# Sandwich attention and FFN kernel: first x tiles kept in their residual buffers, PSUM evacuations balanced by load, prefetches and weight conversions rescheduled

A Trainium2 kernel in raw Bass for eight cores, reviewed for correctness before it was run.

## The reference

~~~python
import numpy as np
import jax
import jax.numpy as jnp
def _softmax(x, axis=-1):
    return jax.nn.softmax(x, axis=axis)
def _gelu(x):
    return jax.nn.gelu(x, approximate=True)
def _silu(x):
    return jax.nn.silu(x)
def _sigmoid(x):
    return jax.nn.sigmoid(x)
def _layernorm(x, axis=-1, eps=1e-5):
    m = jnp.mean(x, axis=axis, keepdims=True)
    v = jnp.var(x, axis=axis, keepdims=True)
    return (x - m) / jnp.sqrt(v + eps)
def _scatter_add(tgt, idx, src, axis=0):
    return tgt.at[idx].add(src)
def _segment_sum(src, seg, n):
    return jax.ops.segment_sum(src, seg, n)
kernel_name = 'mk_sandwich_d1_jaxref_1024_491c61'
def setup_inputs(seed: int = 0):
    np.random.seed(seed)
    _w = jnp.asarray
    def _L0_attn_setup():
        import jax, jax.numpy as jnp
        import numpy as np
        HEADS = 8
        K_SIZE = 64
        key = jax.random.key(seed)
        k1, k2, k3, k4 = jax.random.split(key, 4)
        B, C, D = (4, 2048, 1024)
        return {'x': jax.random.normal(k1, (B, C, D), dtype=jnp.float32), 'Mq': jax.random.normal(k2, (D, HEADS * K_SIZE), dtype=jnp.float32) * 0.02, 'Mk': jax.random.normal(k3, (D, HEADS * K_SIZE), dtype=jnp.float32) * 0.02, 'Mv': jax.random.normal(k4, (D, 1024), dtype=jnp.float32) * 0.02}
    _L0_attn_in = _L0_attn_setup()
    def _L0_ffn_setup():
        import jax, jax.numpy as jnp
        import numpy as np
        DIM = 1024
        HIDDEN = 3072
        SCALE = 1.0 / 127.0
        def _dequant(w_int, dtype):
            return w_int.astype(dtype) * jnp.asarray(SCALE, dtype)
        key = jax.random.key(seed)
        k_x, k_g, k_u, k_d = jax.random.split(key, 4)
        x = jax.random.normal(k_x, (4, 2048, DIM), dtype=jnp.float32)
        w_gate = jax.random.randint(k_g, (HIDDEN, DIM), -127, 128, dtype=jnp.int32)
        w_up = jax.random.randint(k_u, (HIDDEN, DIM), -127, 128, dtype=jnp.int32)
        w_down = jax.random.randint(k_d, (DIM, HIDDEN), -127, 128, dtype=jnp.int32)
        return {'x': x, 'w_gate': w_gate, 'w_up': w_up, 'w_down': w_down}
    _L0_ffn_in = _L0_ffn_setup()
    _d = {
        "L0_attn_x": _L0_attn_in["x"],
        "L0_attn_Mq": _L0_attn_in["Mq"],
        "L0_attn_Mk": _L0_attn_in["Mk"],
        "L0_attn_Mv": _L0_attn_in["Mv"],
        "L0_ffn_w_gate": _L0_ffn_in["w_gate"],
        "L0_ffn_w_up": _L0_ffn_in["w_up"],
        "L0_ffn_w_down": _L0_ffn_in["w_down"],
    }
    _x0 = _d["L0_attn_x"]
    _d["L0_attn_x"] = jax.random.normal(jax.random.fold_in(jax.random.key(seed), 1), (16, 2048, 1024), dtype=_x0.dtype)
    del _x0
    return _d
def reference(L0_attn_x, L0_attn_Mq, L0_attn_Mk, L0_attn_Mv, L0_ffn_w_gate, L0_ffn_w_up, L0_ffn_w_down):
    def _L0_attn_ref(x, Mq, Mk, Mv):
        import jax, jax.numpy as jnp
        import numpy as np
        HEADS = 8
        K_SIZE = 64
        B, C, _ = x.shape
        H, K = (HEADS, K_SIZE)
        V = Mv.shape[1] // H
        q = (x @ Mq).reshape(B, H, C, K)
        k = (x @ Mk).reshape(B, H, C, K)
        v = (x @ Mv).reshape(B, H, C, V)
        scores = jnp.einsum('bhqk,bhck->bhqc', q, k).reshape(B * H, C, C)
        att = jax.nn.softmax(scores / jnp.sqrt(jnp.float32(K)), axis=1)
        att4 = att.reshape(B, C, H, C)
        out = jnp.einsum('bqhc,bhcd->bqhd', att4, v)
        return out.reshape(B, C, H * V)
    def _L0_ffn_ref(x, w_gate, w_up, w_down):
        import jax, jax.numpy as jnp
        import numpy as np
        DIM = 1024
        HIDDEN = 3072
        SCALE = 1.0 / 127.0
        def _dequant(w_int, dtype):
            return w_int.astype(dtype) * jnp.asarray(SCALE, dtype)
        wg = _dequant(w_gate, x.dtype)
        wu = _dequant(w_up, x.dtype)
        wd = _dequant(w_down, x.dtype)
        gate = jnp.einsum('bsd,hd->bsh', x, wg)
        up = jnp.einsum('bsd,hd->bsh', x, wu)
        h = jax.nn.silu(gate) * up
        return jnp.einsum('bsh,dh->bsd', h, wd)
    x = L0_attn_x
    x = x + _layernorm(_L0_attn_ref(_layernorm(x, axis=-1), L0_attn_Mq, L0_attn_Mk, L0_attn_Mv), axis=-1)
    x = x + _layernorm(_L0_ffn_ref(_layernorm(x, axis=-1), L0_ffn_w_gate, L0_ffn_w_up, L0_ffn_w_down), axis=-1)
    return x
~~~

## The kernel before

This version passed the check below.

~~~python
import numpy as np
from contextlib import ExitStack
import concourse.bass as bass
import concourse.mybir as mybir
from concourse.bass_utils import run_bass_kernel_spmd
from concourse.alu_op_type import AluOpType
F32 = mybir.dt.float32
BF16 = mybir.dt.bfloat16
I32 = mybir.dt.int32
AF = mybir.ActivationFunctionType
AL = AluOpType
NB = 2
D = 1024
HID = 3072
NHT = 24
EPS = 1e-5
EPS4 = 1e-5 * (254.0 * 127.0 * 127.0) ** 2
NBLK = 8
NKT = 256
LEAD = 9.0
QUIET = 5
MM = 0.216
SPACE = 3.0
ROW = 1088
class Program:
    ENGINES = ("tensor", "scalar", "vector", "gpsimd", "sync")
    def __init__(self, nc, es):
        self.nc, self.es = nc, es
        self.h, self.count = {}, {}
        self.ops = {e: [] for e in self.ENGINES}
        self.now, self.pending, self.order = 0.0, [], 0
        self.beside = lambda share: None
        for e in ("tensor", "scalar", "vector", "gpsimd"):
            self.sem("c_" + e)
    def sem(self, name):
        self.h[name] = self.es.enter_context(self.nc.semaphore(name))
        self.count[name] = 0
        return name
    def put(self, eng, fn, waits, inc=None, amt=1):
        self.ops[eng].append(([w for w in waits if w is not None], fn, inc, amt))
        if inc is None:
            return None
        self.count[inc] += amt
        return (inc, self.count[inc])
    def act(self, fn, *waits):
        return self.put("scalar", fn, waits, "c_scalar")
    def dve(self, fn, *waits):
        return self.put("vector", fn, waits, "c_vector")
    def pool(self, fn, *waits):
        return self.put("gpsimd", fn, waits, "c_gpsimd")
    def mm(self, out, lhsT, rhs, start, stop, waits=(), done=False):
        return self.put(
            "tensor", lambda t: t.matmul(out, lhsT, rhs, start=start, stop=stop),
            waits, "c_tensor" if done else None)
    def dma(self, eng, dst, src, sem, *waits):
        return self.put(eng, lambda e: e.dma_start(dst, src), waits, sem, 16)
    def flip(self, dst, src, sem, *waits):
        return self.put("sync", lambda e: e.dma_start_transpose(dst, src), waits, sem, 16)
    def later(self, delay, fn):
        self.order += 1
        self.pending.append((self.now + delay, self.order, fn))
    def tick(self, cost):
        self.now += cost
        while True:
            due = sorted(p for p in self.pending if p[0] <= self.now)
            if not due:
                return
            self.pending.remove(due[0])
            due[0][2]()
    def spent(self, cost, share):
        self.tick(cost)
        self.beside(share)
    def drain(self):
        while self.pending:
            self.tick(1.0)
    def flush(self):
        with self.nc.Block("main") as block:
            for name in self.ENGINES:
                def body(eng, ops=self.ops[name]):
                    seen = {}
                    for waits, fn, inc, amt in ops:
                        for s, v in waits:
                            if seen.get(s, 0) < v:
                                seen[s] = v
                                eng.wait_ge(self.h[s], v)
                        if fn is None:
                            continue
                        made = fn(eng)
                        if inc is not None:
                            made.then_inc(self.h[inc], amt)
                getattr(block, name)(body)
def build():
    nc = bass.Bass("TRN2", target_bir_lowering=False, dynamic_dma_scratch_size=16384)
    x_hbm = nc.dram_tensor("x", [NB, 2048, D], F32, kind="ExternalInput").ap()
    mq_hbm = nc.dram_tensor("mq", [D, 512], F32, kind="ExternalInput").ap()
    mk_hbm = nc.dram_tensor("mk", [D, 512], F32, kind="ExternalInput").ap()
    mv_hbm = nc.dram_tensor("mv", [D, D], F32, kind="ExternalInput").ap()
    gu_hbm = nc.dram_tensor("gu", [NHT, 128, 2048], I32, kind="ExternalInput").ap()
    wd_hbm = nc.dram_tensor("wd", [NHT, 128, 1024], I32, kind="ExternalInput").ap()
    out_hbm = nc.dram_tensor("out", [NB, 2048, D], F32, kind="ExternalOutput").ap()
    gu_bf = nc.dram_tensor("gu_bf", [NHT, 128, 2, ROW], BF16, kind="Internal").ap()
    qk_d = nc.dram_tensor("qk_d", [16, 128, 2048], BF16, kind="Internal").ap()
    v_d = nc.dram_tensor("v_d", [NB * 16, 128, 1024], BF16, kind="Internal").ap()
    es = ExitStack()
    P = Program(nc, es)
    def sb(name, shape, dt, scope=es):
        return scope.enter_context(nc.sbuf_tensor(name, shape, dt))
    def pt(name, shape, dt):
        return es.enter_context(nc.psum_tensor(name, shape, dt))
    q_xl = [P.sem(f"q_xl{i}") for i in range(4)]
    q_w = [P.sem(f"q_w{i}") for i in range(5)]
    q_qks = [P.sem(f"q_qks{i}") for i in range(NBLK)]
    q_vs = [P.sem(f"q_vs{i}") for i in range(4)]
    q_x1a = [P.sem(f"q_x1a{i}") for i in range(4)]
    q_qk = [P.sem(f"q_qk{i}") for i in range(2)]
    q_v = [P.sem(f"q_v{i}") for i in range(12)]
    q_x1 = [P.sem(f"q_x1{i}") for i in range(8)]
    q_x2T = [P.sem(f"q_x2T{i}") for i in range(8)]
    q_conv = [P.sem(f"q_conv{i}") for i in range(NHT)]
    q_wgu = [P.sem(f"q_wgu{i}") for i in range(4)]
    q_wd = P.sem("q_wd")
    q_out = [P.sem(f"q_out{i}") for i in range(8)]
    mhalf = sb("mhalf", [128, 2], F32)
    ident = sb("ident", [128, 128], BF16)
    warm = sb("warm", [128, 1], F32)
    bnB = sb("bnB", [128, 96], F32)
    mvB = sb("mvB", [128, 16], F32)
    vfB = sb("vfB", [128, 8], F32)
    rsB = sb("rsB", [128, 8], F32)
    nbB = sb("nbB", [128, 8], F32)
    bnC = sb("bnC", [128, 24], F32)
    mvC = sb("mvC", [128, 4], F32)
    vfC = sb("vfC", [128, 2], F32)
    rsC = sb("rsC", [128, 2], F32)
    nbC = sb("nbC", [128, 2], F32)
    accx = sb("accx", [128, 16], F32)
    rsx = sb("rsx", [128, 16], F32)
    E = sb("E", [128, 10 * 1024], BF16)
    vt = [sb(f"vt{i}", [128, 512], BF16) for i in range(12)]
    qk = [sb(f"qk{i}", [128, 3072], BF16) for i in range(2)]
    x1 = [sb(f"x1_{i}", [128, 1024], F32) for i in range(4)]
    y2 = [sb(f"y2_{i}", [128, 1024], F32) for i in range(3)]
    x2 = [sb(f"x2_{i}", [128, 1024], BF16) for i in range(2)]
    x2T = [sb("x2T0", [128, 8 * 512], BF16)]
    ramp = ExitStack()
    io_p = sb("io_p", [128, 128], F32, ramp)
    io_c = sb("io_c", [128, 128], F32, ramp)
    bnA = sb("bnA", [128, 48], F32, ramp)
    mvA = sb("mvA", [128, 8], F32, ramp)
    vfA = sb("vfA", [128, 4], F32, ramp)
    rsA = sb("rsA", [128, 4], F32, ramp)
    nbA = sb("nbA", [128, 4], F32, ramp)
    xl = [sb(f"xl{i}", [128, 1024], F32, ramp) for i in range(4)]
    xn = [sb(f"xn{i}", [128, 1024], BF16, ramp) for i in range(4)]
    wq = sb("wq", [128, 8 * 512], BF16, ramp)
    wk = sb("wk", [128, 8 * 512], BF16, ramp)
    wv = sb("wv", [128, 8 * 1024], BF16, ramp)
    xnT = [sb(f"xnT{i}", [128, 8 * 512], BF16, ramp) for i in range(2)]
    vst = [sb(f"vst{i}", [128, 4096], BF16, ramp) for i in range(4)]
    qst = [sb(f"qst{i}", [128, 2048], BF16, ramp) for i in range(2)]
    kst = [sb(f"kst{i}", [128, 2048], BF16, ramp) for i in range(2)]
    ramp.close()
    th = sb("th", [128, 512], F32)
    wgu = [sb(f"wgu{i}", [128, 2048], BF16) for i in range(4)]
    hT = sb("hT", [128, NHT * 512], BF16)
    wd = sb("wd_sb", [128, NHT * 1024], BF16)
    y4 = [sb(f"y4_{i}", [128, 1024], F32) for i in range(2)]
    x1 += [sb(f"x1_{i}", [128, 1024], F32) for i in range(4, 8)]
    x2T += [sb("x2T1", [128, 8 * 512], BF16)]
    def turned(name):
        with ExitStack() as early:
            return [early.enter_context(nc.psum_tensor(f"{name}{i}", [128, 1024], BF16)) for i in range(2)]
    O = [pt(f"O{i}", [128, 512], F32) for i in range(2)]
    tpF = turned("tpF")
    F = [pt(f"F{i}", [128, 512], F32) for i in range(2)]
    tp = turned("tp")
    S = pt("S", [128, 2048], F32)
    const_done = P.dve(lambda v: v.memset(mhalf[:, :], -0.5))
    P.pool(lambda g: g.iota(io_p[:, :], pattern=[[0, 128]], base=0, channel_multiplier=1,
                            allow_small_or_imprecise_dtypes=True))
    io_done = P.pool(lambda g: g.iota(io_c[:, :], pattern=[[1, 128]], base=0, channel_multiplier=0,
                                      allow_small_or_imprecise_dtypes=True))
    ident_done = P.dve(lambda v: v.tensor_tensor(ident[:, :], io_p[:, :], io_c[:, :], AL.is_equal), io_done)
    P.act(lambda a: a.activation(warm[:, :], mhalf[:, 0:1], AF.Identity, bias=mhalf[:, 1:2],
                                 scale=mhalf[:, 0:1]), const_done)
    def ln_stats(src, bn, mv, vf, rs, s, eps, *waits):
        P.dve(lambda v: v.bn_stats(bn[:, 12 * s:12 * s + 6], src[:, 0:512]), *waits)
        t = P.dve(lambda v: v.bn_stats(bn[:, 12 * s + 6:12 * s + 12], src[:, 512:1024]))
        return ln_rstd(bn, mv, vf, rs, s, eps, t)
    def ln_rstd(bn, mv, vf, rs, s, eps, t):
        t = P.dve(lambda v: v.bn_aggr(mv[:, 2 * s:2 * s + 2], bn[:, 12 * s:12 * s + 12]), t)
        t = P.dve(lambda v: v.tensor_scalar(
            vf[:, s:s + 1], mv[:, 2 * s + 1:2 * s + 2], eps, None, AL.add), t)
        return P.pool(lambda g: g.tensor_tensor(
            rs[:, s:s + 1], vf[:, s:s + 1], mhalf[:, 0:1], AL.pow), t, const_done)
    def ln_apply(dst, src, mv, rs, s, *waits):
        return P.dve(lambda v: v.tensor_scalar(
            dst[:, :], src[:, :], mv[:, 2 * s:2 * s + 1], rs[:, s:s + 1],
            AL.subtract, AL.mult), *waits)
    def ln_shift(mv, rs, nb, s, ready):
        return P.pool(lambda g: g.tensor_scalar(
            nb[:, s:s + 1], mv[:, 2 * s:2 * s + 1], rs[:, s:s + 1], -1.0, AL.mult, AL.mult), ready)
    def ln_scale(dst, y, rs, nb, s, *waits):
        return P.act(lambda a: a.activation(dst[:, :], y[:, :], AF.Identity, bias=nb[:, s:s + 1],
                                            scale=rs[:, s:s + 1]), *waits)
    def add_tile(xt, y, *waits):
        return P.dve(lambda v: v.tensor_tensor(xt[:, :], xt[:, :], y[:, :], AL.add), *waits)
    xl_tok, xl_free, xn_tok, xn_read, xnT_tok, tp_free, proj_done = {}, {}, {}, {}, {}, {}, {}
    def load_x(T, *waits):
        xl_tok[T] = P.dma("sync" if T < 8 else "scalar", xl[T % 4][:, :],
                          x_hbm[T // 16, 128 * (T % 16):128 * (T % 16 + 1), :],
                          q_xl[T % 4], *waits)
    def ln1(T):
        s = T % 4
        ready = ln_stats(xl[s], bnA, mvA, vfA, rsA, s, EPS, xl_tok[T])
        busy = xn_read[T - 4] if T >= 4 else None
        ready = ln_shift(mvA, rsA, nbA, s, ready)
        def finish():
            t = xl_free[T] = xn_tok[T] = ln_scale(xn[s], xl[s], rsA, nbA, s, ready, busy)
            if T + 4 < 32:
                load_x(T + 4, t, w_tok["k0"])
        P.later(2.2, finish)
    def xnT_part(T):
        return bass.AP(xnT[T // 4 % 2], 128 * (T % 4), [[4096, 128], [512, 8], [1, 128]])
    def turn(T):
        dst = xnT_part(T)
        if T < 20:
            bank, free = tp[T % 2], tp_free.get(T - 2)
        else:
            name, _ = next_bank(narrow)
            bank, free = tpF[int(name[1])], bank_free[name]
        for dt in range(8):
            first = [xn_tok[T], free, ident_done] if dt == 0 else ()
            done = P.put("tensor", lambda e, dt=dt: e.transpose(
                bank[:, 128 * dt:128 * (dt + 1)], xn[T % 4][:, 128 * dt:128 * (dt + 1)],
                ident[:, :]), first, "c_tensor" if dt == 7 else None)
        xn_read[T] = done
        over = proj_done[T // 4 - 2] if T >= 8 else None
        if T in (0, 1, 2, 3, 4, 6) or T >= 20 and T % 2:
            t = P.dve(lambda v: v.tensor_copy(dst, bank[:, :]), done, over)
        else:
            t = P.act(lambda a: a.copy(dst, bank[:, :]), done, over)
        xnT_tok[T] = t
        if T < 20:
            tp_free[T] = t
        else:
            bank_free[name] = t
    evac_n = [0]
    def evac(dst, bank, done, *waits):
        evac_n[0] += 1
        if evac_n[0] % 2:
            return P.dve(lambda v: v.tensor_copy(dst, bank), done, *waits)
        return P.act(lambda a: a.copy(dst, bank), done, *waits)
    bank_free = {}
    qk_stored, v_stored, v_ev = {}, {}, {}
    wide = [(f"{n}{i}", t[i][:, :]) for n, t in (("O", O), ("F", F)) for i in range(2)]
    narrow = wide[2:]
    rotation = [0]
    def next_bank(banks):
        rotation[0] += 1
        return banks[rotation[0] % len(banks)]
    def proj_units(blk, banks):
        par, pair = blk % 2, blk // 2
        xT = xnT[par]
        qk_ev = {}
        def group(lhs, rhs, ready):
            name, ap = next_bank(banks)
            done = None
            for dt in range(8):
                first = [bank_free.get(name), *ready] if dt == 0 else ()
                done = P.mm(ap, lhs(dt), rhs(dt), dt == 0, dt == 7, first, done=dt == 7)
                if dt == 3:
                    P.spent(4 * MM, 0.5)
            return name, ap, done
        def qk_unit(which, i):
            w, st = (wq, qst[par]) if which == 0 else (wk, kst[par])
            ready = [*w_ready[which], *(xnT_tok[4 * blk + j] for j in range(4))]
            name, ap, done = group(lambda dt: w[:, 512 * dt + 128 * i:512 * dt + 128 * (i + 1)],
                                   lambda dt: xT[:, 512 * dt:512 * (dt + 1)], ready)
            dst = bass.AP(st, 256 * i, [[2048, 128], [1024, 2], [1, 256]])
            prev = [qk_stored[blk - 2]] if blk >= 2 else []
            qk_ev[i] = bank_free[name] = evac(dst, ap, done, *prev)
            if i == 3:
                qk_store(which)
        def keys_at_once():
            ready = [xnT_tok[4 * blk + j] for j in range(4)]
            four, done = [next_bank(banks) for i in range(4)], []
            for dt in range(8):
                for i, (name, ap) in enumerate(four):
                    first = [bank_free.get(name), *ready, *w_ready[1][:1]] if dt == 0 else \
                        w_ready[1][1:] if dt == 4 else ()
                    tok = P.mm(ap, wk[:, 512 * dt + 128 * i:512 * dt + 128 * (i + 1)],
                               xT[:, 512 * dt:512 * (dt + 1)], dt == 0, dt == 7, first, done=dt == 7)
                    done.append(tok)
                P.spent(4 * MM, 0.5)
            for i, (name, ap) in enumerate(four):
                dst = bass.AP(kst[par], 256 * i, [[2048, 128], [1024, 2], [1, 256]])
                qk_ev[i] = bank_free[name] = evac(dst, ap, done[28 + i])
            qk_store(1)
        def narrow_unit(which, i, g):
            w, st = (wq, qst[par]) if which == 0 else (wk, kst[par])
            name, ap = next_bank(banks)
            for dt in range(8):
                first = [bank_free.get(name), *w_ready[which],
                         *(xnT_tok[4 * blk + 2 * g + j] for j in range(2))] if dt == 0 else ()
                done = P.mm(ap[:, 0:256], w[:, 512 * dt + 128 * i:512 * dt + 128 * (i + 1)],
                            xT[:, 512 * dt + 256 * g:512 * dt + 256 * (g + 1)], dt == 0, dt == 7, first,
                            done=dt == 7)
            P.spent(4 * MM, 0.5)
            qk_ev[g, i] = bank_free[name] = evac(
                st[:, 1024 * g + 256 * i:1024 * g + 256 * (i + 1)], ap[:, 0:256], done)
            if g and i == 3:
                qk_store(which, [qk_ev[a, n] for a in range(2) for n in range(4)])
        def qk_store(which, ev=None):
            st, ev = (qst, kst)[which][par], ev or [qk_ev[n] for n in range(4)]
            row = 2 * blk * 128 * 2048 + 1024 * which
            def store():
                qk_stored[blk] = P.dma(
                    "scalar", bass.AP(qk_d.tensor, row, [[2048, 128], [128 * 2048, 2], [1, 1024]]),
                    bass.AP(st, 0, [[2048, 128], [1024, 2], [1, 1024]]), q_qks[blk], *ev)
            P.later(1.4, store)
        def v_unit(j, c2):
            ready = [w_tok[f"v{c2}"], xnT_tok[4 * blk + j]]
            name, ap, done = group(lambda dt: xT[:, 512 * dt + 128 * j:512 * dt + 128 * (j + 1)],
                                   lambda dt: wv[:, 1024 * dt + 512 * c2:1024 * dt + 512 * (c2 + 1)],
                                   ready)
            if j == 3 and c2 == 1:
                proj_done[blk] = done
            half, hh = j % 2, j // 2
            st = vst[2 * (pair % 2) + half]
            dst = bass.AP(st, 2048 * c2 + 256 * par + 128 * hh, [[4096, 128], [512, 4], [1, 128]])
            v_ev[blk, j, c2] = bank_free[name] = evac(dst, ap, done, v_stored.get((pair - 2, half)))
            if par and hh == 1 and c2 == 1:
                b, ev = pair // 2, [v_ev[2 * pair + p, half + 2 * a, c]
                                    for p in range(2) for a in range(2) for c in range(2)]
                def store():
                    v_stored[pair, half] = P.dma(
                        "scalar" if pair % 2 == 0 else "sync",
                        bass.AP(v_d.tensor, (16 * b + half) * 131072 + 512 * (pair % 2),
                                [[1024, 128], [2 * 131072, 8], [1, 512]]),
                        bass.AP(st, 0, [[4096, 128], [512, 8], [1, 512]]), q_vs[2 * (pair % 2) + half], *ev)
                if pair % 2:
                    store()
                else:
                    P.later(1.4, store)
        units = [lambda w=w, i=i: qk_unit(w, i) for w in range(2) for i in range(4)]
        units += [lambda j=j, c=c: v_unit(j, c) for j in range(4) for c in range(2)]
        if blk == 0:
            units[4:8] = [keys_at_once]
        if blk == 1:
            units[0:8] = [lambda w=w, i=i, g=g: narrow_unit(w, i, g)
                          for g in range(2) for w in range(2) for i in range(4)]
        return units
    qk_tok, v_tok, exp_tok, rs_tok, vs_tok, av_tok = {}, {}, {}, {}, {}, {}
    s_done, x1_tok, x1_out, y2_tok = {}, {}, {}, {}
    x2T_tok, s_at, o_free = {}, [0.0], []
    def load_qk(G):
        buf, ready = qk[G % 2], [qk_stored[G // 2], s_done.get(16 * (G - 2) + 15)]
        P.dma("sync", buf[:, 0:2048], qk_d[G, :, :], q_qk[G % 2], *ready)
        for lo in (0, 64):
            qk_tok[G] = P.dma("sync", buf[lo:lo + 64, 2048:3072], qk_d[G, 64 - lo:128 - lo, 1024:2048],
                              q_qk[G % 2], *ready)
    def v_slot(K, c):
        return 6 * c + K % 6
    def load_v(K, c):
        b, t, i = K // 128, K % 16, v_slot(K, c)
        v_tok[K, c] = P.dma("sync", vt[i][:, :], v_d[16 * b + t, :, 512 * c:512 * (c + 1)], q_v[i],
                            v_stored[2 * b + c, t % 2], av_tok[K - 6, c] if K >= 6 else None)
    def load_x1(n):
        x1_tok[n] = P.dma("scalar" if n < 4 else "sync", x1[n % 8][:, :],
                          x_hbm[n // 16, 128 * (n % 16):128 * (n % 16 + 1), :],
                          q_x1a[n] if n < 4 else q_x1[n % 8],
                          x1_out[n - 8] if n >= 8 else None, *(ramp_idle if 4 <= n < 8 else ()))
    def s_unit(K):
        G, t = K // 16, K % 16
        s_at[0] = P.now
        if t == 0 and G + 1 < 16:
            load_qk(G + 1)
        if t == 12:
            load_x1(2 * G)
            load_x1(2 * G + 1)
        buf = qk[G % 2]
        m, half = t // 2, t % 2
        own, other = (1024, 2048) if m % 2 == 0 else (2048, 1024)
        col = 256 * (m // 2) + 128 * half
        for c in range(2):
            waits = [exp_tok.get(K - 1), qk_tok[G], *s_first] if c == 0 else ()
            P.mm(S[:, 1024 * c:1024 * c + 512], buf[0:64, own + col:own + col + 128],
                 buf[0:64, 512 * c:512 * (c + 1)], True, True, waits)
            done = P.mm(S[:, 1024 * c + 512:1024 * c + 1024], buf[64:128, other + col:other + col + 128],
                        buf[64:128, 512 * c:512 * (c + 1)], True, True, done=c == 1)
        s_first.clear()
        s_done[K] = done
        to = bass.AP(E, 1024 * (K % 4), [[10240, 128], [1024 * (4 + K % 6 - K % 4), 2], [1, 1024]])
        exp_tok[K] = P.act(
            lambda s: s.activation(to, S[:, :], AF.Exp, scale=0.125, accum_out=accx[:, K % 16:K % 16 + 1]),
            done, av_tok[K - 4, 0] if K >= 4 else None, av_tok[K - 6, 1] if K >= 6 else None)
        P.later((9.0, 9.0, 6.5, 3.6)[K % 4], lambda: v_scale(K, 0))
        P.later((20.0, 15.5, 14.0, 11.0)[K % 4], lambda: v_scale(K, 1))
    def v_scale(K, c):
        if (K, c) in vs_tok:
            return
        r, v_ = rsx[:, K % 16:K % 16 + 1], vt[v_slot(K, c)]
        if c == 0:
            rs_tok[K] = P.dve(lambda v: v.reciprocal(r, accx[:, K % 16:K % 16 + 1]), exp_tok[K])
        vs_tok[K, c] = P.dve(lambda v: v.tensor_scalar(v_[:, :], v_[:, :], r, None, AL.mult),
                             rs_tok[K], v_tok[K, c])
    def av_unit(K, c):
        v_scale(K, c)
        v_, j = vt[v_slot(K, c)], K % 4
        base = 1024 * (4 + K % 6 if c else K % 4)
        for h in range(4):
            col = base + 512 * (h % 2) + 256 * (h // 2)
            for d in range(2):
                waits = []
                if h == 0 and d == 0:
                    waits = [vs_tok[K, c]] + (o_free if j == 0 else [])
                tok = P.mm(O[d][:, 128 * h:128 * (h + 1)], E[:, col + 128 * d:col + 128 * (d + 1)],
                           v_[:, 128 * h:128 * (h + 1)], j == 0 and h == 0, j == 3 and h == 3,
                           waits, done=h == 3 and d == 1)
        av_tok[K, c] = tok
        if K + 6 < NKT:
            load_v(K + 6, c)
        if j == 3:
            unload(K // 4, c, tok)
    def unload(Q, c, done):
        G, u = Q // 4, 2 * (Q // 4) + c
        y = y2[u % 3]
        ev = []
        for d in range(2):
            part = y[:, 512 * d:512 * (d + 1)]
            if Q % 4:
                t = P.dve(lambda v, d=d, part=part: v.tensor_tensor(part, part, O[d][:, :], AL.add),
                          done, y2_tok[u, d])
            elif d == 0:
                t = P.act(lambda a, d=d, part=part: a.copy(part, O[d][:, :]), done, y2_tok.get((u - 3, d)))
            else:
                t = P.dve(lambda v, d=d, part=part: v.tensor_copy(part, O[d][:, :]), done,
                          y2_tok.get((u - 3, d)))
            y2_tok[u, d] = t
            ev.append(t)
        o_free[:] = ev
        if Q % 4 == 3:
            P.later(1.5, lambda: half_stats(G, c, 0))
            if G == 1:
                P.later(4.1, lambda: half_stats(G, c, 1))
            else:
                hooks[side_at[0] + 4] = lambda: P.later(1.5, lambda: half_stats(G, c, 1))
    def half_stats(G, c, d):
        u, s = 2 * G + c, 2 * (G % 2) + d
        o, y = 12 * s + 6 * c, y2[u % 3]
        t = P.dve(lambda v: v.bn_stats(bnB[:, o:o + 6], y[:, 512 * d:512 * (d + 1)]), y2_tok[u, d])
        if c:
            ln2(G, d, t)
    def ln2(G, d, stats):
        blk, n, s = G // 2, 2 * G + d, 2 * (G % 2) + d
        xt, jj = x1[n % 8], 2 * (G % 2) + d
        shift = ln_shift(mvB, rsB, nbB, s, ln_rstd(bnB, mvB, vfB, rsB, s, EPS, stats))
        halves = [y2[(2 * G + c) % 3][:, 512 * d:512 * (d + 1)] for c in range(2)]
        def scale():
            t = [P.act(lambda e, part=part: e.activation(
                part, part, AF.Identity, bias=nbB[:, s:s + 1], scale=rsB[:, s:s + 1]), shift)
                for part in halves]
            P.later(1.3, lambda: residual(t))
        def residual(scaled):
            for c in range(2):
                t = y2_tok[2 * G + c, d] = P.dve(lambda v, c=c: v.tensor_tensor(
                    xt[:, 512 * c:512 * (c + 1)], xt[:, 512 * c:512 * (c + 1)], halves[c], AL.add),
                    scaled[c], x1_tok[n])
            P.later(4.0, lambda: stats3(t))
        def stats3(t):
            ready = ln_stats(xt, bnB, mvB, vfB, rsB, 4 + s, EPS, t)
            P.later(4.0, lambda: flip(ready))
        def flip(ready):
            t = ln_apply(x2[d], xt, mvB, rsB, 4 + s, ready, x2T_tok.get(n - 2))
            dst = bass.AP(x2T[blk % 2], 128 * jj, [[4096, 128], [512, 8], [1, 128]])
            x2T_tok[n] = P.flip(dst, x2[d][:, :], q_x2T[4 * (blk % 2) + jj], t,
                                *([up_done[blk - 2]] if blk >= 2 else ramp_idle if blk else ()))
        P.later(2.2, scale)
    up_done = {}
    wgu_tok, wgu_read, th_read, gu_free, ln4_done = {}, {}, {}, {}, {}
    def load_wgu(i):
        ht = i % NHT
        wgu_tok[i] = P.dma("sync", bass.AP(wgu[i % 4], 0, [[2048, 128], [1024, 2], [1, 1024]]),
                           gu_bf[ht, :, :, 0:1024], q_wgu[i % 4],
                           conv_tok[ht], *([wgu_read[i - 4]] if i >= 4 else xl_idle))
    def gate_unit(n, ht):
        i = NHT * n + ht
        w, xT = wgu[i % 4], x2T[n % 2]
        for dt in range(8):
            first = [wgu_tok[i], bank_free.get("F0"),
                     *(x2T_tok[4 * n + j] for j in range(4))] if dt == 0 else ()
            done = P.mm(F[0][:, :], w[:, 128 * dt:128 * (dt + 1)], xT[:, 512 * dt:512 * (dt + 1)],
                        dt == 0, dt == 7, first, done=dt == 7)
            if dt == 3:
                P.spent(4 * MM, 0.5)
        t_ = th
        tanh = P.act(lambda s: s.activation(t_[:, :], F[0][:, :], AF.Tanh, scale=1.0 / 254.0),
                     done, th_read[i - 1] if i else None, *(() if i else th_idle))
        def finish():
            bank_free["F0"] = gated[i] = P.dve(lambda v: v.scalar_tensor_tensor(
                t_[:, :], t_[:, :], 1.0, F[0][:, :], AL.add, AL.mult), tanh)
        P.later(0.7, finish)
    gated = {}
    def up_unit(n, ht):
        i = NHT * n + ht
        w, xT, t_ = wgu[i % 4], x2T[n % 2], th
        for dt in range(8):
            first = [bank_free.get("F1")] if dt == 0 else ()
            done = P.mm(F[1][:, :], w[:, 1024 + 128 * dt:1024 + 128 * (dt + 1)],
                        xT[:, 512 * dt:512 * (dt + 1)], dt == 0, dt == 7, first, done=dt == 7)
            if dt == 3:
                P.spent(4 * MM, 0.5)
        wgu_read[i] = done
        if ht == NHT - 1:
            up_done[n] = done
        if i + 4 < NHT * NBLK:
            load_wgu(i + 4)
        dst = hT[:, 512 * ht:512 * (ht + 1)]
        bank_free["F1"] = th_read[i] = h_done[i] = P.dve(
            lambda v: v.tensor_tensor(dst, t_[:, :], F[1][:, :], AL.mult), done, gated[i],
            *(hT_idle if i < NHT else ()))
    h_done = {}
    def down_unit(n, j, part):
        half = part // 2
        for ht in range(12 * (part % 2), 12 * (part % 2) + 12):
            first = []
            if ht == 0:
                first = [bank_free[f"F{half}"], h_done[NHT * n + NHT - 2], *wd_tok]
            elif ht == NHT - 1:
                first = [h_done[NHT * n + NHT - 1]]
            tok = P.mm(F[half][:, :], hT[:, 512 * ht + 128 * j:512 * ht + 128 * (j + 1)],
                       wd[:, 1024 * ht + 512 * half:1024 * ht + 512 * (half + 1)],
                       ht == 0, ht == NHT - 1, first, done=ht == NHT - 1)
            if ht % 12 == 5:
                P.spent(6 * MM, 0.5)
        if part % 2:
            half_out(n, j, half, tok)
    def half_out(n, j, half, done):
        m = 4 * n + j
        y, s = y4[m % 2], m % 2
        busy, lo = ln4_done.get(m - 2), 512 * half
        if m == 4 * NBLK - 1:
            return last_half(half, done)
        if half == 0:
            t = P.act(lambda a: a.copy(y[:, 0:512], F[0][:, :]), done, busy)
        else:
            t = P.dve(lambda v: v.tensor_copy(y[:, 512:1024], F[1][:, :]), done, busy)
        bank_free[f"F{half}"] = t
        def stats():
            o = 12 * s + 6 * half
            b = P.dve(lambda v: v.bn_stats(bnC[:, o:o + 6], y[:, lo:lo + 512]), t)
            if half:
                b = P.dve(lambda v: v.bn_aggr(mvC[:, 2 * s:2 * s + 2], bnC[:, 12 * s:12 * s + 12]), b)
                b = P.dve(lambda v: v.tensor_scalar(
                    vfC[:, s:s + 1], mvC[:, 2 * s + 1:2 * s + 2], EPS4, None, AL.add), b)
                b = P.pool(lambda g: g.tensor_tensor(
                    rsC[:, s:s + 1], vfC[:, s:s + 1], mhalf[:, 0:1], AL.pow), b, const_done)
                b = ln_shift(mvC, rsC, nbC, s, b)
                P.later(2.5, lambda: scale(b))
        def scale(ready):
            t = ln_scale(y, y, rsC, nbC, s, ready)
            P.later(1.2, lambda: residual(t))
        def residual(t):
            ln4_done[m] = add_tile(x1[m % 8], y, t)
            P.later(1.0, store)
        def store():
            x1_out[m] = P.dma("sync", out_hbm[m // 16, 128 * (m % 16):128 * (m % 16 + 1), :],
                              x1[m % 8][:, :], q_out[m % 8], ln4_done[m])
        P.later(0.8, stats)
    def last_half(half, done):
        m = 4 * NBLK - 1
        s, xt, y = m % 2, x1[m % 8], y4[m % 2]
        o = 12 * s + 6 * half
        b = P.dve(lambda v: v.bn_stats(bnC[:, o:o + 6], F[half][:, :]), done)
        if not half:
            return
        b = P.dve(lambda v: v.bn_aggr(mvC[:, 2 * s:2 * s + 2], bnC[:, 12 * s:12 * s + 12]), b)
        b = P.dve(lambda v: v.tensor_scalar(
            vfC[:, s:s + 1], mvC[:, 2 * s + 1:2 * s + 2], EPS4, None, AL.add), b)
        b = P.pool(lambda g: g.tensor_tensor(
            rsC[:, s:s + 1], vfC[:, s:s + 1], mhalf[:, 0:1], AL.pow), b, const_done)
        shift = ln_shift(mvC, rsC, nbC, s, b)
        busy = ln4_done[m - 2]
        right = P.dve(lambda v: v.tensor_scalar(
            y[:, 512:1024], F[1][:, :], mvC[:, 2 * s:2 * s + 1], rsC[:, s:s + 1],
            AL.subtract, AL.mult), b, busy)
        left = P.act(lambda a: a.activation(y[:, 0:512], F[0][:, :], AF.Identity, bias=nbC[:, s:s + 1],
                                            scale=rsC[:, s:s + 1]), shift, busy)
        for h, t in ((1, right), (0, left)):
            lo = 512 * h
            t = P.dve(lambda v, lo=lo: v.tensor_tensor(
                xt[:, lo:lo + 512], xt[:, lo:lo + 512], y[:, lo:lo + 512], AL.add), t)
            P.dma("sync", out_hbm[m // 16, 128 * (m % 16):128 * (m % 16 + 1), lo:lo + 512],
                  xt[:, lo:lo + 512], q_out[m % 8], t)
    side = []
    for K in range(NKT + 3):
        side.append(("s", K, 0) if K < NKT else None)
        Q, c = ((K // 4, 0), (K // 4 - 1, 0), (K // 4 - 1, 1), (K // 4 - 1, 1))[(K + 1) % 4]
        lo = 4 * Q + 2 * (K % 4 in (0, 2))
        side += [("av", lo, c), ("av", lo + 1, c)] if Q >= 0 else [None, None]
        side.append(None)
    side_at, hooks = [0], {}
    side += [None] * 4
    def run_side(upto):
        while side_at[0] < min(upto, len(side)):
            unit = side[side_at[0]]
            if unit and unit[0] == "s":
                if P.now - s_at[0] < SPACE and upto - side_at[0] < 6:
                    return
                s_unit(unit[1])
                P.tick(0.64)
            elif unit:
                av_unit(*unit[1:])
                P.tick(0.45)
            side_at[0] += 1
            if side_at[0] in hooks:
                hooks.pop(side_at[0])()
    w_tok, conv_tok, wd_tok, s_first = {}, {}, [], []
    for T in range(4):
        load_x(T)
    def load_w(name, q, w, src, cols, rows, part, *waits):
        lo, n = rows
        at, width = part
        w_tok[name] = P.dma(
            "gpsimd", bass.AP(w, lo * cols + at, [[8 * cols, 128], [cols, n], [1, width]]),
            bass.AP(src.tensor, 128 * lo * cols + at, [[cols, 128], [128 * cols, n], [1, width]]),
            q_w[q], *waits)
    load_w("q", 0, wq, mq_hbm, 512, (0, 8), (0, 512), xl_tok[0])
    ln1(0)
    load_w("k0", 1, wk, mk_hbm, 512, (0, 4), (0, 512))
    P.tick(1.75)
    ln1(1)
    load_w("k1", 2, wk, mk_hbm, 512, (4, 4), (0, 512))
    P.tick(1.75)
    w_ready = [[w_tok["q"]], [w_tok["k0"], w_tok["k1"]]]
    ln1(2)
    turn(0)
    ln1(3)
    P.tick(1.75)
    turn(1)
    P.tick(1.75)
    turn(2)
    P.tick(1.75)
    turn(3)
    def convert(c, *waits):
        conv_tok[c] = P.dma(
            "gpsimd", bass.AP(gu_bf.tensor, c * 256 * ROW, [[2 * ROW, 128], [ROW, 2], [1, 1024]]),
            bass.AP(gu_hbm.tensor, c * 262144, [[2048, 128], [1024, 2], [1, 1024]]), q_conv[c], *waits)
    u0, u1 = proj_units(0, wide), proj_units(1, wide)
    for unit in u0[0:4]:
        unit()
        P.tick(4 * MM)
    ln1(4)
    ln1(5)
    load_w("v0", 3, wv, mv_hbm, 1024, (0, 8), (0, 512))
    u0[4]()
    turn(4)
    turn(5)
    ln1(6)
    ln1(7)
    load_w("v1", 4, wv, mv_hbm, 1024, (0, 8), (512, 512))
    for unit in u1[0:8]:
        unit()
    turn(6)
    turn(7)
    for unit in u1[8:16]:
        unit()
    first = u0[5::2] + u0[6::2] + u1[16::2] + u1[17::2]
    rest = [u for blk in (2, 3) for u in proj_units(blk, wide)]
    norm_at = {17: 8, 18: 9, 19: 10, 20: 11,
               25: 12, 26: 13, 27: 14, 28: 15, 34: 16, 36: 17, 38: 18, 40: 19}
    turn_at = {24: 8, 25: 9, 26: 10, 27: 11, 33: 12, 34: 13, 35: 14, 36: 15, 49: 16, 51: 17, 53: 18, 55: 19}
    early_conv = {22 + 5 * c: c for c in range(8)}
    later_conv = {(4 + u // 16, u % 16): 8 + c for c, u in enumerate(4 + 7 * c // 2 for c in range(16))}
    for u, unit in enumerate(first + rest, 16):
        if u in turn_at:
            turn(turn_at[u])
        if u in norm_at:
            ln1(norm_at[u])
        unit()
        if u in early_conv:
            convert(early_conv[u], ("c_tensor", P.count["c_tensor"]))
        P.tick(4 * MM)
    o_free += [bank_free["O0"], bank_free["O1"]]
    s_first += [tp_free[18], tp_free[19]]
    load_qk(0)
    for K in range(6):
        for c in range(2):
            load_v(K, c)
    main = [0.0]
    def beside_proj(share):
        main[0] += share
        if main[0] > QUIET:
            run_side(int(4 * (32 + LEAD) * (main[0] - QUIET) / (64 - QUIET)))
    P.beside = beside_proj
    for blk in range(4, 8):
        for u, unit in enumerate(proj_units(blk, narrow)):
            if blk < 7 and u in (0, 2, 4, 6):
                ln1(4 * (blk + 1) + u // 2)
            if blk < 7 and u in (5, 8, 11, 14):
                turn(4 * (blk + 1) + u // 3 - 1)
            unit()
            if (blk, u) in later_conv:
                convert(later_conv[blk, u], ("c_tensor", P.count["c_tensor"]))
            if blk == 7 and u in (3, 6, 9, 12):
                xl_idle = [*(xl_free[T] for T in range(28, 32)), xn_read[28]]
                load_wgu(u // 3 - 1)
            P.spent(4 * MM, 0.5)
    th_idle = [xl_free[T] for T in range(28, 32)]
    hT_idle = [proj_done[7], *(xn_read[T] for T in range(28, 32))]
    ramp_idle = [proj_done[7], qk_stored[6], qk_stored[7], *(v_stored[p, h] for p in (2, 3) for h in range(2))]
    def load_wd(c, *waits):
        src = bass.AP(wd_hbm.tensor, 2 * c * 131072, [[1024, 128], [131072, 2], [1, 1024]])
        dst = bass.AP(wd, 2 * c * 1024, [[NHT * 1024, 128], [1024, 2], [1, 1024]])
        wd_tok[:] = [P.dma("gpsimd", dst, src, q_wd, *ramp_idle, *waits)]
    first_block = {}
    for c in range(12):
        first_block[6 + 4 * c // 3] = lambda *w, c=c: load_wd(c, *w)
    UNITS = 2 * NHT + 16
    main = [0.0]
    def beside_ffn(share):
        main[0] += share
        run_side(int(4 * (32 * (1 + main[0] / UNITS) + LEAD)))
    P.beside = beside_ffn
    for n in range(NBLK):
        for ht in range(NHT):
            for unit in (gate_unit, up_unit):
                unit(n, ht)
                P.spent(4 * MM, 0.5)
            if n == 0 and ht in first_block:
                first_block[ht](("c_tensor", P.count["c_tensor"]))
        for j in range(4):
            for part in range(4):
                down_unit(n, j, part)
                P.spent(6 * MM, 0.5)
    P.drain()
    for i in range(8):
        P.put("sync", None, [(q_out[i], P.count[q_out[i]])])
    P.flush()
    es.close()
    return nc
_CACHE = {}
def kernel(L0_attn_x, L0_attn_Mq, L0_attn_Mk, L0_attn_Mv,
           L0_ffn_w_gate, L0_ffn_w_up, L0_ffn_w_down):
    x = np.ascontiguousarray(np.asarray(L0_attn_x, dtype=np.float32))
    mq = np.ascontiguousarray(np.asarray(L0_attn_Mq, dtype=np.float32))
    mk = np.ascontiguousarray(np.asarray(L0_attn_Mk, dtype=np.float32))
    mv = np.ascontiguousarray(np.asarray(L0_attn_Mv, dtype=np.float32))
    wg = np.asarray(L0_ffn_w_gate, dtype=np.int32).reshape(NHT, 128, 8, 128)
    wu = np.asarray(L0_ffn_w_up, dtype=np.int32).reshape(NHT, 128, 8, 128)
    gu = np.ascontiguousarray(np.stack([wg, wu], axis=1).transpose(0, 4, 1, 3, 2)).reshape(NHT, 128, 2048)
    wd = np.asarray(L0_ffn_w_down, dtype=np.int32).reshape(D, NHT, 128)
    wd = np.ascontiguousarray(wd.transpose(1, 2, 0))
    if "nc" not in _CACHE:
        _CACHE["nc"] = build()
    nc = _CACHE["nc"]
    in_maps = []
    for c in range(8):
        in_maps.append({
            "x": x[NB * c:NB * (c + 1)],
            "mq": mq, "mk": mk, "mv": mv, "gu": gu, "wd": wd,
        })
    res = run_bass_kernel_spmd(nc, in_maps, core_ids=list(range(8)))
    return np.concatenate([r["out"] for r in res.results], axis=0)
~~~

## The change

The first four tiles of x are loaded once into their residual buffers `x1[0..3]` and normalised from there, which saves a second load and lets `xl` take tiles 4 to 7 early. Projection evacuations go to whichever of VectorE and ScalarE has the smaller modelled backlog, instead of strictly alternating. The first q/k and v loads, the gate/up conversions and the `wd` load are spread to earlier or finer points, and the attention layernorm's scale is emitted slightly later.

~~~diff
--- before.py
+++ after.py
@@ -29,8 +29,9 @@
         self.h, self.count = {}, {}
         self.ops = {e: [] for e in self.ENGINES}
         self.now, self.pending, self.order = 0.0, [], 0
         self.beside = lambda share: None
+        self.busy = {"scalar": 0.0, "vector": 0.0}
         for e in ("tensor", "scalar", "vector", "gpsimd"):
             self.sem("c_" + e)
     def sem(self, name):
         self.h[name] = self.es.enter_context(self.nc.semaphore(name))
@@ -41,12 +42,15 @@
         if inc is None:
             return None
         self.count[inc] += amt
         return (inc, self.count[inc])
-    def act(self, fn, *waits):
-        return self.put("scalar", fn, waits, "c_scalar")
-    def dve(self, fn, *waits):
-        return self.put("vector", fn, waits, "c_vector")
+    def act(self, fn, *waits, cost=0.6, lag=0.0):
+        return self.put(self.loaded("scalar", cost, lag), fn, waits, "c_scalar")
+    def dve(self, fn, *waits, cost=0.6, lag=0.0):
+        return self.put(self.loaded("vector", cost, lag), fn, waits, "c_vector")
+    def loaded(self, eng, cost, lag):
+        self.busy[eng] = max(self.busy[eng], self.now + lag) + cost
+        return eng
     def pool(self, fn, *waits):
         return self.put("gpsimd", fn, waits, "c_gpsimd")
     def mm(self, out, lhsT, rhs, start, stop, waits=(), done=False):
         return self.put(
@@ -110,9 +114,8 @@
     q_xl = [P.sem(f"q_xl{i}") for i in range(4)]
     q_w = [P.sem(f"q_w{i}") for i in range(5)]
     q_qks = [P.sem(f"q_qks{i}") for i in range(NBLK)]
     q_vs = [P.sem(f"q_vs{i}") for i in range(4)]
-    q_x1a = [P.sem(f"q_x1a{i}") for i in range(4)]
     q_qk = [P.sem(f"q_qk{i}") for i in range(2)]
     q_v = [P.sem(f"q_v{i}") for i in range(12)]
     q_x1 = [P.sem(f"q_x1{i}") for i in range(8)]
     q_x2T = [P.sem(f"q_x2T{i}") for i in range(8)]
@@ -195,31 +198,35 @@
             rs[:, s:s + 1], vf[:, s:s + 1], mhalf[:, 0:1], AL.pow), t, const_done)
     def ln_apply(dst, src, mv, rs, s, *waits):
         return P.dve(lambda v: v.tensor_scalar(
             dst[:, :], src[:, :], mv[:, 2 * s:2 * s + 1], rs[:, s:s + 1],
-            AL.subtract, AL.mult), *waits)
+            AL.subtract, AL.mult), *waits, cost=0.85)
     def ln_shift(mv, rs, nb, s, ready):
         return P.pool(lambda g: g.tensor_scalar(
             nb[:, s:s + 1], mv[:, 2 * s:2 * s + 1], rs[:, s:s + 1], -1.0, AL.mult, AL.mult), ready)
     def ln_scale(dst, y, rs, nb, s, *waits):
         return P.act(lambda a: a.activation(dst[:, :], y[:, :], AF.Identity, bias=nb[:, s:s + 1],
-                                            scale=rs[:, s:s + 1]), *waits)
+                                            scale=rs[:, s:s + 1]), *waits, cost=1.3)
     def add_tile(xt, y, *waits):
         return P.dve(lambda v: v.tensor_tensor(xt[:, :], xt[:, :], y[:, :], AL.add), *waits)
+    x1_tok = {}
     xl_tok, xl_free, xn_tok, xn_read, xnT_tok, tp_free, proj_done = {}, {}, {}, {}, {}, {}, {}
     def load_x(T, *waits):
-        xl_tok[T] = P.dma("sync" if T < 8 else "scalar", xl[T % 4][:, :],
-                          x_hbm[T // 16, 128 * (T % 16):128 * (T % 16 + 1), :],
-                          q_xl[T % 4], *waits)
+        dst, q = (x1[T], q_x1[T]) if T < 4 else (xl[T % 4], q_xl[T % 4])
+        xl_tok[T] = P.dma("sync" if T < 8 else "scalar", dst[:, :],
+                          x_hbm[T // 16, 128 * (T % 16):128 * (T % 16 + 1), :], q, *waits)
+        if T < 4:
+            x1_tok[T] = xl_tok[T]
     def ln1(T):
         s = T % 4
-        ready = ln_stats(xl[s], bnA, mvA, vfA, rsA, s, EPS, xl_tok[T])
+        src = x1[T] if T < 4 else xl[s]
+        ready = ln_stats(src, bnA, mvA, vfA, rsA, s, EPS, xl_tok[T])
         busy = xn_read[T - 4] if T >= 4 else None
         ready = ln_shift(mvA, rsA, nbA, s, ready)
         def finish():
-            t = xl_free[T] = xn_tok[T] = ln_scale(xn[s], xl[s], rsA, nbA, s, ready, busy)
-            if T + 4 < 32:
-                load_x(T + 4, t, w_tok["k0"])
+            t = xl_free[T] = xn_tok[T] = ln_scale(xn[s], src, rsA, nbA, s, ready, busy)
+            if 8 <= T + 4 < 32:
+                load_x(T + 4, t)
         P.later(2.2, finish)
     def xnT_part(T):
         return bass.AP(xnT[T // 4 % 2], 128 * (T % 4), [[4096, 128], [512, 8], [1, 128]])
     def turn(T):
@@ -238,20 +245,18 @@
         over = proj_done[T // 4 - 2] if T >= 8 else None
         if T in (0, 1, 2, 3, 4, 6) or T >= 20 and T % 2:
             t = P.dve(lambda v: v.tensor_copy(dst, bank[:, :]), done, over)
         else:
-            t = P.act(lambda a: a.copy(dst, bank[:, :]), done, over)
+            t = P.act(lambda a: a.copy(dst, bank[:, :]), done, over, cost=1.0, lag=0.5)
         xnT_tok[T] = t
         if T < 20:
             tp_free[T] = t
         else:
             bank_free[name] = t
-    evac_n = [0]
     def evac(dst, bank, done, *waits):
-        evac_n[0] += 1
-        if evac_n[0] % 2:
-            return P.dve(lambda v: v.tensor_copy(dst, bank), done, *waits)
-        return P.act(lambda a: a.copy(dst, bank), done, *waits)
+        if max(P.busy["vector"], P.now + 4 * MM) <= max(P.busy["scalar"], P.now + 4 * MM):
+            return P.dve(lambda v: v.tensor_copy(dst, bank), done, *waits, cost=0.75, lag=4 * MM)
+        return P.act(lambda a: a.copy(dst, bank), done, *waits, cost=0.7, lag=4 * MM)
     bank_free = {}
     qk_stored, v_stored, v_ev = {}, {}, {}
     wide = [(f"{n}{i}", t[i][:, :]) for n, t in (("O", O), ("F", F)) for i in range(2)]
     narrow = wide[2:]
@@ -351,9 +356,9 @@
             units[0:8] = [lambda w=w, i=i, g=g: narrow_unit(w, i, g)
                           for g in range(2) for w in range(2) for i in range(4)]
         return units
     qk_tok, v_tok, exp_tok, rs_tok, vs_tok, av_tok = {}, {}, {}, {}, {}, {}
-    s_done, x1_tok, x1_out, y2_tok = {}, {}, {}, {}
+    s_done, x1_out, y2_tok = {}, {}, {}
     x2T_tok, s_at, o_free = {}, [0.0], []
     def load_qk(G):
         buf, ready = qk[G % 2], [qk_stored[G // 2], s_done.get(16 * (G - 2) + 15)]
         P.dma("sync", buf[:, 0:2048], qk_d[G, :, :], q_qk[G % 2], *ready)
@@ -366,16 +371,17 @@
         b, t, i = K // 128, K % 16, v_slot(K, c)
         v_tok[K, c] = P.dma("sync", vt[i][:, :], v_d[16 * b + t, :, 512 * c:512 * (c + 1)], q_v[i],
                             v_stored[2 * b + c, t % 2], av_tok[K - 6, c] if K >= 6 else None)
     def load_x1(n):
-        x1_tok[n] = P.dma("scalar" if n < 4 else "sync", x1[n % 8][:, :],
-                          x_hbm[n // 16, 128 * (n % 16):128 * (n % 16 + 1), :],
-                          q_x1a[n] if n < 4 else q_x1[n % 8],
+        if n < 4:
+            return
+        x1_tok[n] = P.dma("sync", x1[n % 8][:, :],
+                          x_hbm[n // 16, 128 * (n % 16):128 * (n % 16 + 1), :], q_x1[n % 8],
                           x1_out[n - 8] if n >= 8 else None, *(ramp_idle if 4 <= n < 8 else ()))
     def s_unit(K):
         G, t = K // 16, K % 16
         s_at[0] = P.now
-        if t == 0 and G + 1 < 16:
+        if t == 0 and 1 < G + 1 < 16:
             load_qk(G + 1)
         if t == 12:
             load_x1(2 * G)
             load_x1(2 * G + 1)
@@ -393,9 +399,10 @@
         s_done[K] = done
         to = bass.AP(E, 1024 * (K % 4), [[10240, 128], [1024 * (4 + K % 6 - K % 4), 2], [1, 1024]])
         exp_tok[K] = P.act(
             lambda s: s.activation(to, S[:, :], AF.Exp, scale=0.125, accum_out=accx[:, K % 16:K % 16 + 1]),
-            done, av_tok[K - 4, 0] if K >= 4 else None, av_tok[K - 6, 1] if K >= 6 else None)
+            done, av_tok[K - 4, 0] if K >= 4 else None, av_tok[K - 6, 1] if K >= 6 else None,
+            cost=2.2, lag=0.7)
         P.later((9.0, 9.0, 6.5, 3.6)[K % 4], lambda: v_scale(K, 0))
         P.later((20.0, 15.5, 14.0, 11.0)[K % 4], lambda: v_scale(K, 1))
     def v_scale(K, c):
         if (K, c) in vs_tok:
@@ -458,9 +465,10 @@
         shift = ln_shift(mvB, rsB, nbB, s, ln_rstd(bnB, mvB, vfB, rsB, s, EPS, stats))
         halves = [y2[(2 * G + c) % 3][:, 512 * d:512 * (d + 1)] for c in range(2)]
         def scale():
             t = [P.act(lambda e, part=part: e.activation(
-                part, part, AF.Identity, bias=nbB[:, s:s + 1], scale=rsB[:, s:s + 1]), shift)
+                part, part, AF.Identity, bias=nbB[:, s:s + 1], scale=rsB[:, s:s + 1]), shift,
+                cost=0.8)
                 for part in halves]
             P.later(1.3, lambda: residual(t))
         def residual(scaled):
             for c in range(2):
@@ -475,9 +483,9 @@
             t = ln_apply(x2[d], xt, mvB, rsB, 4 + s, ready, x2T_tok.get(n - 2))
             dst = bass.AP(x2T[blk % 2], 128 * jj, [[4096, 128], [512, 8], [1, 128]])
             x2T_tok[n] = P.flip(dst, x2[d][:, :], q_x2T[4 * (blk % 2) + jj], t,
                                 *([up_done[blk - 2]] if blk >= 2 else ramp_idle if blk else ()))
-        P.later(2.2, scale)
+        P.later(3.4, scale)
     up_done = {}
     wgu_tok, wgu_read, th_read, gu_free, ln4_done = {}, {}, {}, {}, {}
     def load_wgu(i):
         ht = i % NHT
@@ -631,8 +639,10 @@
     load_w("k0", 1, wk, mk_hbm, 512, (0, 4), (0, 512))
     P.tick(1.75)
     ln1(1)
     load_w("k1", 2, wk, mk_hbm, 512, (4, 4), (0, 512))
+    for T in range(4, 8):
+        load_x(T, w_tok["k0"])
     P.tick(1.75)
     w_ready = [[w_tok["q"]], [w_tok["k0"], w_tok["k1"]]]
     ln1(2)
     turn(0)
@@ -670,25 +680,29 @@
     rest = [u for blk in (2, 3) for u in proj_units(blk, wide)]
     norm_at = {17: 8, 18: 9, 19: 10, 20: 11,
                25: 12, 26: 13, 27: 14, 28: 15, 34: 16, 36: 17, 38: 18, 40: 19}
     turn_at = {24: 8, 25: 9, 26: 10, 27: 11, 33: 12, 34: 13, 35: 14, 36: 15, 49: 16, 51: 17, 53: 18, 55: 19}
-    early_conv = {22 + 5 * c: c for c in range(8)}
-    later_conv = {(4 + u // 16, u % 16): 8 + c for c, u in enumerate(4 + 7 * c // 2 for c in range(16))}
+    early_conv = {22 + 7 * c // 2: c for c in range(8)}
+    later_conv = {(4 + u // 16, u % 16): 8 + c for c, u in enumerate(8 + 10 * c // 3 for c in range(16))}
     for u, unit in enumerate(first + rest, 16):
         if u in turn_at:
             turn(turn_at[u])
         if u in norm_at:
             ln1(norm_at[u])
         unit()
+        if u == 50:
+            load_qk(0)
+            load_qk(1)
+        if u in (54, 56, 58):
+            for K in (u - 54, u - 53):
+                load_v(K, 0)
         if u in early_conv:
             convert(early_conv[u], ("c_tensor", P.count["c_tensor"]))
         P.tick(4 * MM)
     o_free += [bank_free["O0"], bank_free["O1"]]
     s_first += [tp_free[18], tp_free[19]]
-    load_qk(0)
     for K in range(6):
-        for c in range(2):
-            load_v(K, c)
+        load_v(K, 1)
     main = [0.0]
     def beside_proj(share):
         main[0] += share
         if main[0] > QUIET:
@@ -710,14 +724,10 @@
     th_idle = [xl_free[T] for T in range(28, 32)]
     hT_idle = [proj_done[7], *(xn_read[T] for T in range(28, 32))]
     ramp_idle = [proj_done[7], qk_stored[6], qk_stored[7], *(v_stored[p, h] for p in (2, 3) for h in range(2))]
     def load_wd(c, *waits):
-        src = bass.AP(wd_hbm.tensor, 2 * c * 131072, [[1024, 128], [131072, 2], [1, 1024]])
-        dst = bass.AP(wd, 2 * c * 1024, [[NHT * 1024, 128], [1024, 2], [1, 1024]])
-        wd_tok[:] = [P.dma("gpsimd", dst, src, q_wd, *ramp_idle, *waits)]
-    first_block = {}
-    for c in range(12):
-        first_block[6 + 4 * c // 3] = lambda *w, c=c: load_wd(c, *w)
+        wd_tok[:] = [P.dma("gpsimd", wd[:, 1024 * c:1024 * (c + 1)], wd_hbm[c, :, :], q_wd,
+                           *ramp_idle, *waits)]
     UNITS = 2 * NHT + 16
     main = [0.0]
     def beside_ffn(share):
         main[0] += share
@@ -727,10 +737,12 @@
         for ht in range(NHT):
             for unit in (gate_unit, up_unit):
                 unit(n, ht)
                 P.spent(4 * MM, 0.5)
-            if n == 0 and ht in first_block:
-                first_block[ht](("c_tensor", P.count["c_tensor"]))
+                if n == 0 and 3 <= 2 * ht + (unit is up_unit) <= 41:
+                    at = 2 * ht + (unit is up_unit) - 3
+                    for c in range(24 * at // 39, 24 * (at + 1) // 39):
+                        load_wd(c, ("c_tensor", P.count["c_tensor"]))
         for j in range(4):
             for part in range(4):
                 down_unit(n, j, part)
                 P.spent(6 * MM, 0.5)
~~~

## The check

The check is the build for the chip, then a run in the instruction-level simulator with its race detector on. The run must end, and the outputs must be finite and agree with the reference within bounds. The ways it can end:

A. it passes
B. a data race: two accesses to the same memory (SBUF, PSUM or DRAM) that nothing orders, a PSUM bank conflict among them
C. a semaphore race: a wait that different increments can meet, or an increment or clear that is not ordered with a wait and can change what the wait sees
D. deadlock or hang: instructions wait on each other for ever, whether the build finds the cycle, the simulator stops, or the run times out
E. NaN or inf turns up in an output or on the way
F. wrong values: finite, but they differ from the reference by more than the check allows
G. a read of memory that was never written or still holds another tile's data, or an access out of bounds
H. the build refuses the kernel: no space, an operand or instruction that the hardware rules do not allow, or a check of the builder such as low-precision accumulation
I. the chip stops the program with an error

## The review, before the run

**Deadlock.** Every wait takes a token returned by an earlier `put`, so emission order is a valid order for all queues. What could break is a dictionary read before its `later` callback has filled it, or filled with a stale token.

**x1[0..3].** Written by `load_x` on `q_x1[T]` (value 16). VectorE reads it after `xl_tok[T]`, and ScalarE reads it through the DVE and Pool chain. The in-place residual waits on `scaled[c]`, a later `c_scalar` value than `ln_scale`, so the write follows the read. The next increment of `q_x1[T]` is `load_x1(T+8)`, which waits on `x1_out[T]`. These buffers lie outside the `ramp` scope, so nothing aliases them.

**Stat slots mvA, vfA, rsA, nbA at T=4..7.** `load_x(4..7)` no longer waits for `ln_scale` of T-4, so the old chain protecting these slots is gone. Another chain remains. `turn(0..3)` all copy on VectorE, before `ln1(4)`. Each copy waits on a transpose that waited on `xn_tok[T]`. VectorE's writes, and the Pool writes that wait on them, therefore follow every reader of tiles 0..3. From T=8 on the load again waits on `t`.

**xl.** T=4..7 is now its first use, and `q_xl` starts at 16. T=8 waits on ScalarE's read of T=4.

**evac.** The engine choice changes, but the token belongs to the engine chosen, and `bank_free`, `qk_ev` and `v_ev` carry it. Both engines already handled these access patterns. Reuse of `qst` and `vst` is guarded by `qk_stored[blk - 2]` and `v_stored.get((pair - 2, half))`.

**Early loads.** At u=50 both `load_qk(0)` and `load_qk(1)` need `qk_stored[0]`. Block 0 stored q and k earlier, so the token is 32 and covers both. `1 < G + 1 < 16` skips only G=1. `load_v(K, 0)` at u=54, 56, 58 needs `v_stored[0, *]`, emitted soon after u=30 and 31. The c=1 loads stay after the loop. Slots 0..11 are all first uses.

**Conversions.** Early keys are 22, 25, 29, 32, 36, 39, 43, 46. Later offsets run 8, 11, 14 up to 58. All are distinct and inside 64 units, so all 24 `conv_tok` entries exist before use.

**wd.** The 39 positions map onto c=0..23 exactly once and finish at ht=20. The final token is 24*16=384, read by the down units after the last load is emitted. Layout and the cast on the gpsimd queue match the old form. Loads now start at ht=2. By my layout `wd` covers the tail of `wv`, both `xnT` and `vst0..2`. `ramp_idle` covers these through `proj_done[7]` and the `v_stored` tokens.

**Least trusted: `P.later(3.4, scale)`.** The residual must update `y2_tok` before `unload` reuses the slot three uses later. In the usual case the hook fires 12 side slots before that reuse. The residual needs 1.5+3.4+1.3=6.2, at most about 8.8 with tick rounding where the ticks are 0.864. In projection 12 slots cost about 12, and in the FFN about 15. For G=1 the delay is 4.1+3.4+1.3=8.8, at most about 11.4, against 16 slots of about 16.

`x2T_tok` must exist at the first gate unit. The last unload for block 0 is side slot 138, emitted at share 55.5. Seventeen ticks of 0.864 and the side work leave about 24.4. The chain needs 4.1+3.4+1.3+4+4=16.8, at most about 21.1 with rounding. Later blocks have 22 slots of slack in the slow down units.

**Numerics and space.** Arithmetic and allocations are unchanged, and four semaphores are removed.

Chances: A 90, B 4, C 1, D 1, E 0.5, F 1.5, G 0.5, H 1.3, I 0.2.

Forecast: A

## The result

The version passed the check. It also gave the right result on a Trainium2 chip.

## Why

The evidence is one passing check and one right result on a chip. There is no run with a part left out, so the reasons below come from the code.

**First x tiles in `x1[0..3]`.** `load_x` writes them once on `q_x1[T]`, and `x1_tok[T] = xl_tok[T]` hands the same token to the residual. ScalarE reads the tile in `ln_scale`. Much later, VectorE overwrites it in `residual`, after waiting on `scaled[c]`, a later count of `c_scalar`. The next load into the same buffer waits on `x1_out[n - 8]`, so the second 16 on `q_x1[T]` cannot be mistaken for the first. These four buffers are allocated before the `ramp` scope and share no space with it. Had they come from `x1_4` to `x1_7`, which are allocated after `ramp.close()`, early loads would have landed on ramp buffers.

**Statistics slots for tiles 4 to 7.** The old load of tile 4 waited on tile 0's `ln_scale`. The new `load_x(T, w_tok["k0"])` does not. The slots in `mvA`, `rsA` and `nbA` are still ordered, because `turn` copies tiles 0 to 3 on VectorE (`if T in (0, 1, 2, 3, 4, 6)`). Each copy waits for a transpose that waited on `xn_tok[T]`, and these copies stand before `ln1(4)` in the vector queue. Pool's rewrites wait on VectorE in turn. Moving those copies to ScalarE would remove this chain. Projection evacuations that happen to land on VectorE might still order the two. That variant was not run.

**Evacuation by modelled load.** `P.busy` only chooses the engine. The token comes from that engine's own counter and is stored in `bank_free` and in `qk_ev` or `v_ev`, and the next matmul group on that bank waits for it. A wrong cost estimate therefore costs time, not order. A token tied to the old engine could have let a matmul write a bank that was still being read.

**Early q/k and v loads.** `load_qk(0)` and `load_qk(1)` both use `qk_stored[0]`. Its value by then is 32, the total of the q store and the k store. The early v loads cover only c = 0. They need `v_stored[0, *]`, which belongs to the projection units at u = 30 and 31, while the loads stand at u = 54, 56 and 58. The c = 1 loads need pair 1 and stay after the loop. The condition `1 < G + 1 < 16` drops exactly the load of group 1 that was moved.

**The finer `wd` load.** The 39 positions split 24 slices with no gap and no repeat, because the bounds are consecutive values of `24 * at // 39`. All 24 share `q_wd`, and the matmuls wait for 384. The Trainium skill's DMA page says only the full count shows that all data has landed, and 384 is the full total. A lost slice would have left columns of `wd` without weights.

**The later attention scale, 3.4 instead of 2.2.** Which token is picked up here depends on modelled time, as it does wherever a `later` callback fills a dictionary. `unload` takes `y2_tok.get((u - 3, d))`, which must by then be the residual's token. From the c = 1 unload that ends one group to the first c = 1 unload of the next there are 16 side slots. For d = 1 the hook uses 4 of them and the remaining chain is 1.5 + 3.4 + 1.3 = 6.2 units, except that G = 1 has no hook and a chain of 4.1 + 3.4 + 1.3 = 8.8 units against all 16. A much larger delay could have picked up the older add token and let a copy overwrite data not yet scaled, or left `x2T_tok` unfilled when the first gate unit reads it. How large a delay is safe was not run.

## On a chip

The simulator shows one interleaving under its own timing, but the order here rests on semaphores and on the order of each engine's queue, and the chip run gave the right result. The Trainium skill's VectorE page says a same-engine read after write without a semaphore can read stale data on silicon; in the code, `ln_rstd` waits on `t` at each dependent step. How much margin remains in other runs on a chip rests on nothing shown.

## The review in hindsight

The forecast was right. The deciding step was the one on the statistics slots: it saw that "the old chain protecting these slots is gone" and then found the remaining chain through `turn(0..3)` on VectorE. It also settled the two counts that could easily be off, the 24 slices of `wd` and the q/k token of 32.

The step it trusted least, the 3.4 delay, was worked out in emission time, which is the right measure because `y2_tok` is filled when a callback runs. Its slot durations were averages. `run_side` can hold back and then catch up, so the margin is an estimate and not a bound. The pass is consistent with it but does not measure it.

One small omission: for `evac` it did not mention `o_free`, which takes the last tokens of `O0` and `O1` after the loop. These come from the same dictionary, so the conclusion stands.

## What to carry to other kernels

When a load loses a wait, list everything that wait protected, including small scratch slots, and find another chain for each. When an operation moves between engines, check that the token stored for the buffer comes from the engine actually used. When one DMA is split into many on one semaphore, count the pieces and check that the reader waits for the full total. When a callback fills a dictionary of tokens, a changed delay can change which token the next user picks up, so compare the two in emission order.
